# A change to a kernel

A Trainium2 kernel in raw Bass. Each change is traced through the code before it is run; then its result is given, and at the end why.

## The inputs

From the reference program:

~~~python
kernel_name = 'mk_xattn_seq_d1_seqx_r4_c5e457'
~~~

The reference program's inputs, by name, type and shape:

~~~text
x: float32 [4, 512, 512]
ctx_2048: float32 [4, 64, 512]
mask_Bx1xSxS2_ff0: float32 [4, 1, 512, 64]
L0_xattn_Wq: float32 [512, 512]
L0_xattn_bq: float32 [512]
L0_xattn_Wk: float32 [512, 128]
L0_xattn_bk: float32 [128]
L0_xattn_Wv: float32 [512, 128]
L0_xattn_bv: float32 [128]
L0_xattn_Wo: float32 [512, 512]
L0_xattn_bo: float32 [512]
L0_xattn_gamma: float32 [512]
L0_xattn_beta: float32 [512]
~~~

## The kernel

This version passes the check below. Parts that the changes do not touch are left out, as marked.

~~~python
from contextlib import ExitStack
import numpy as np
import concourse.bass as bass
from concourse import mybir
ALU = mybir.AluOpType
ACT = mybir.ActivationFunctionType
AX = mybir.AxisListType
F32 = mybir.dt.float32
F32R = mybir.dt.float32r
BF16 = mybir.dt.bfloat16
P = 128
B, L, S, D = 4, 512, 64, 512
NH, KVH = 32, 8
HD = D // NH
NC = D // P
HPC = NH // NC
KPC = KVH // NC
PAIRS = HPC // 2
GRP = NH // KVH
BLK = 32
NB = L // BLK
EPS = 1e-6
SCALE = 0.25
C_ID, C_HEAD = 0, P
C_HALF = C_HEAD + GRP
C_PART = C_HALF + 2
C_EARLY = C_PART + 1
C_MASK, C_SPREAD = C_EARLY, C_EARLY + P
C_MAX = C_SPREAD + NC * P
C_SUM = C_MAX + PAIRS * P
C_ALL = C_SUM + (NC + 2) * BLK
ITEMS = {
# ... lines 33 to 37 left out
BEFORE = len(ITEMS["lead"]) + len(ITEMS["first"])
PER_LOOP = len(ITEMS["loop"])
def item(b, name, part):
    at = ITEMS[part].index(name)
    if part == "lead":
        return at
    if part == "first":
        return len(ITEMS["lead"]) + at
    return PER_LOOP * b - PER_LOOP + BEFORE + at
def bank_of(name, part):
    return item(1, name, part) % 2
def cross_attention(nc, x_t, x_n, ctx_t, mask_t, wq, bq, wk, bk, wv, bv, wo, bo, gamma, beta, consts, out):
    with ExitStack() as ctx:
        def sb(name, shape, dt=F32):
            return ctx.enter_context(nc.sbuf_tensor(name, shape, dt))
        def sem(name):
            return ctx.enter_context(nc.semaphore(name))
        const = sb("const", [P, C_ALL])
        const_r = sb("const_r", [P, C_MAX - C_EARLY], F32R)
        ctx_sb = sb("ctx_sb", [P, NC, B * S])
        wk_sb = sb("wk_sb", [P, NC, P])
# ... lines 59 to 68 left out
        wo_lo = sb("wo_lo", [P, NC, D], F32R)
        xt_raw = sb("xt_raw", [P, NC, L])
        x_hi = sb("x_hi", [P, NC, L], F32R)
        x_lo = sb("x_lo", [P, NC, L], F32R)
        kt = sb("kt", [P, B * S])
        kt_hi = sb("kt_hi", [P, B * S], F32R)
# ... lines 75 to 105 left out
        ps_s = ctx.enter_context(nc.psum_tensor("ps_s", [P, PAIRS, L], F32))
        ps_o = ctx.enter_context(nc.psum_tensor("ps_o", [P, L], F32))
        ps_z = ctx.enter_context(nc.psum_tensor("ps_z", [P, L], F32))
        ps_w = ctx.enter_context(nc.psum_tensor("ps_w", [P, 2, L], F32))
        k_in = sem("k_in")
        early_in = sem("early_in")
        const_in = sem("const_in")
        bk_in = sem("bk_in")
        bq_in = sem("bq_in")
# ... lines 115 to 136 left out
        wo_lo_ready = sem("wo_lo_ready")
        x_hi_ready = sem("x_hi_ready")
        x_lo_ready = sem("x_lo_ready")
        k_ready = sem("k_ready")
        v_ready = sem("v_ready")
# ... lines 142 to 166 left out
        resid_done = sem("resid_done")
        stats_done = sem("stats_done")
        mean_done = sem("mean_done")
        gamma_done = sem("gamma_done")
        eps_done = sem("eps_done")
        rstd_done = sem("rstd_done")
        scaled = sem("scaled")
        y_ready = sem("y_ready")
        end_y_ready = sem("end_y_ready")
        pick = o_hi[:, 0:KVH * P // L, :].rearrange("p c n -> p (c n)")
        block = ctx.enter_context(nc.Block())
        def row(a):
            return a.rearrange("(o n) -> o n", o=1)
        @block.sync
        def _(sp):
            sp.dma_start(ctx_sb[:], ctx_t).then_inc(k_in, 16)
            sp.dma_start(const[:, 0:C_EARLY], consts[:, 0:C_EARLY]).then_inc(early_in, 16)
            sp.dma_start(bk_sb[:], bk).then_inc(bk_in, 16)
            for k in range(NC):
                sp.dma_start(xt_raw[:, k, :], x_t[0, k]).then_inc(x_in[k], 16)
            sp.dma_start(bq_sb[:], bq).then_inc(bq_in, 16)
            sp.dma_start(const[:, C_EARLY:C_ALL], consts[:, C_EARLY:C_ALL]).then_inc(const_in, 16)
            for h in range(2):
                sp.dma_start(mask_raw[h * S:(h + 1) * S, :], mask_t[0]).then_inc(mask_in, 16)
            sp.dma_start(wv_sb[:], wv.rearrange("(k p) n -> p k n", p=P)).then_inc(v_in, 16)
            sp.dma_start(bv_sb[:], row(bv).broadcast_to([P, P])).then_inc(v_in, 16)
            sp.dma_start(bo_sb[:], row(bo).broadcast_to([P, D])).then_inc(vec_in, 16)
            sp.dma_start(gamma_sb[:], row(gamma).broadcast_to([P, D])).then_inc(vec_in, 16)
            sp.dma_start(beta_sb[:], row(beta).broadcast_to([P, D])).then_inc(vec_in, 16)
            for t in range(NC):
                sp.dma_start(res_x[:, t, :], wo[t * P:(t + 1) * P, :]).then_inc(res_in[t], 16)
            def store(bt, t):
                sp.wait_ge(y_ready, 4 * bt + t + 1)
                sp.dma_start(out[bass.ds((bt * NC + t) * P, P), :], y[:, t, :]).then_inc(y_dma[t], 16)
            def load_next(b):
                sp.wait_ge(x_lo_ready, 4 * b + 4)
                for k in range(NC):
                    sp.dma_start(xt_raw[:, k, :], x_t[b + 1, k] if isinstance(b, int) else
                                 x_t[bass.ds(b + 1, 1), k].rearrange("o p n -> (o p) n")).then_inc(x_in[k], 16)
                sp.wait_ge(mask_ready, b + 1)
                for h in range(2):
                    sp.dma_start(mask_raw[h * S:(h + 1) * S, :], mask_t[b + 1] if isinstance(b, int) else
                                 mask_t[bass.ds(b + 1, 1)].rearrange("o p n -> (o p) n")).then_inc(mask_in, 16)
            def tails(b, part):
                if part == "last":
                    sp.wait_ge(x_lo_ready, 4 * b + 4)
                for t in range(NC):
                    if part == "first":
                        sp.wait_ge(wo_lo_ready, t + 1)
                    elif part == "loop":
                        sp.wait_ge(resid_done, 4 * b - 4 + t + 1)
                    place, loaded = (xt_raw, last_x_in) if part == "last" else (res_x, res_in)
                    sp.dma_start(place[:, t, :], x_n[bass.ds((b * NC + t) * P, P), :]).then_inc(loaded[t], 16)
                    if part == "loop":
                        store(b - 1, t)
                if part == "last":
                    for t in range(NC):
                        store(b - 1, t)
            load_next(0)
            tails(0, "first")
            with sp.Fori(1, B - 1) as b:
                load_next(b)
                tails(b, "loop")
            tails(B - 1, "last")
            for t in range(2):
                store(B - 1, t)
            for t in range(2, NC):
                sp.wait_ge(end_y_ready, t - 1)
                sp.dma_start(out[((B - 1) * NC + t) * P:((B - 1) * NC + t + 1) * P, :], y[:, t, :]).then_inc(y_dma[t], 16)
            for t in range(NC):
                sp.wait_ge(y_dma[t], 16 * (B + 1))
        @block.tensor
        def _(pe):
            mm = nc.tensor.matmul
            def q_item(b, c, bank, free=None, halfway=None):
                dst = ps_w[:, bank, :]
                if free:
                    pe.wait_ge(*free)
                for k in range(NC):
                    if halfway and k == 2:
                        halfway()
                    if c == 0:
                        if isinstance(b, int) and b == 0:
                            pe.wait_ge(wq_lo_ready, k + 1)
                        pe.wait_ge(x_lo_ready, 4 * b + k + 1)
                    wh = wq_hi[:, k, c * P:(c + 1) * P]
                    wl = wq_lo[:, k, c * P:(c + 1) * P]
                    mm(dst, wh, x_hi[:, k, :], start=k == 0, stop=False)
                    mm(dst, wh, x_lo[:, k, :], start=False, stop=False)
                    last = mm(dst, wl, x_hi[:, k, :], start=False, stop=k == NC - 1)
                last.then_inc(item_done, 1)
            def spread_item(bt, c, bank, free=None, second=0):
                pe.wait_ge(rsum_ready, bt + 1 + second)
                if free:
                    pe.wait_ge(*free)
                sel = const_r[:, C_SPREAD - C_EARLY + c * P:C_SPREAD - C_EARLY + (c + 1) * P]
                mm(ps_w[:, bank, :], sel, rsum_parts[:, second, :], start=True, stop=True).then_inc(item_done, 1)
            def out_products(dst, c, t, first=True):
                oh = o_hi[:, c, t * P:(t + 1) * P]
                ol = o_lo[:, c, t * P:(t + 1) * P]
                mm(dst, oh, wo_hi[:, c, :], start=first and c == 0, stop=False, skip_group_check=True)
                mm(dst, oh, wo_lo[:, c, :], start=False, stop=False, skip_group_check=True)
                return mm(dst, ol, wo_hi[:, c, :], start=False, stop=c == NC - 1, skip_group_check=True)
            def out_item(bt, t, bank, free=None):
                if free:
                    pe.wait_ge(*free)
                pe.wait_ge(o_lo_ready, 4 * bt + 4)
                for c in range(NC):
                    last = out_products(ps_w[:, bank, :], c, t)
                last.then_inc(item_done, 1)
            def scores(b, c):
# ... lines 278 to 282 left out
                for j in range(PAIRS):
# ... lines 284 to 288 left out
                    mm(ps_s[:, j, :], k_blk[:, 1, kv, g:g + 2, :], q, start=False, stop=False, skip_group_check=True)
                    last = mm(ps_s[:, j, :], const_r[:, C_MASK - C_EARLY:C_MASK - C_EARLY + P], mask_parts[:],
                              start=False, stop=True, skip_group_check=True)
                    if j % 2 == 1:
                        last.then_inc(scores_done, 1)
            def shift(b, c):
                if isinstance(b, int) and b == 0 and c == 0:
                    pe.wait_ge(neg_pick_ready, 1)
                pe.wait_ge(max_ready, 4 * b + c + 1)
                for j in range(PAIRS):
                    last = mm(ps_s[:, j, :], neg_pick[:, j * P:(j + 1) * P], max_rows[:],
                              start=False, stop=True, skip_group_check=True)
                    if j % 2 == 1:
                        last.then_inc(shifted, 1)
            def outputs(b, c):
                i = 4 * b + c
                pe.wait_ge(exp_done, 2 * i + 2)
                if not (isinstance(i, int) and i == 0):
                    pe.wait_ge(o_copied, i)
                if c == 0:
                    pe.wait_ge(v_ready, b + 1)
                for j in range(PAIRS):
                    mm(ps_o[BLK * j:BLK * (j + 1), :], v_blk[:, KPC * c + j // 2, :, :], probs[:, c % 2, j, :],
                       start=True, stop=True)
            def sums(b, c, split=False):
                if c == 0 and isinstance(b, int) and b == 0:
                    pe.wait_ge(v_copied, 2)
                elif c == 0:
                    pe.wait_ge(z_read, b)
                if split and c == 3:
                    pe.wait_ge(z_read, b + 1)
                rows = c + 2 if split and c >= 2 else c
                for j in range(PAIRS):
                    last = mm(ps_z[BLK * j:BLK * (j + 1), :], const[:, C_SUM + rows * BLK:C_SUM + (rows + 1) * BLK],
                              probs[:, c % 2, j, :], start=c == 0 or split and c == 3,
                              stop=c == NC - 1 or split and c == 2, skip_group_check=True)
                last.then_inc(pv_done, 1)
            def shift_with_values(b, c, before, split=False):
                last_step = (b, c - 1) if c else (b - 1, NC - 1)
                if before:
                    outputs(*last_step)
                shift(b, c)
                if not before:
                    outputs(*last_step)
                sums(*last_step, split)
            pe.wait_ge(k_in, 2 * 16)
            for k in range(NC):
                last = mm(ps_o[:, 0:B * S], wk_sb[:, k, :], ctx_sb[:, k, :], start=k == 0, stop=k == NC - 1)
            last.then_inc(kt_done, 1)
            def v_item(b):
                if b == 0:
                    pe.wait_ge(v_in, 2 * 16)
                if b == 2:
                    pe.wait_ge(v_copied, 1)
                for k in range(NC):
                    for h in range(2):
                        last = mm(ps_z[h * S:(h + 1) * S, b * P:(b + 1) * P], ctx_sb[:, k, b * S:(b + 1) * S],
                                  wv_sb[:, k, :], start=k == 0, stop=k == NC - 1)
                last.then_inc(v_done, 1)
            def replicate(half):
                for part, parts in enumerate((kt_hi, kt_lo)):
                    if half == 0:
                        pe.wait_ge(kt_split, part + 1)
                    elif part:
                        pe.wait_ge(rep_copied_d, 1)
                    else:
                        pe.wait_ge(rep_copied_a, 1)
                    for i in range(KVH // 2):
# ... lines 357 to 361 left out
            replicate(0)
            q_item(0, 0, bank_of("Q0", "lead"), halfway=lambda: replicate(1))
            pe.wait_ge(const_rounded, 1)
            pe.wait_ge(rep_copied_a, 2)
            pe.wait_ge(rep_copied_d, 2)
            def pair_of_steps(b, part):
                tail = part == "loop"
                if part == "lead":
                    v_item(0)
                    v_item(1)
                scores(b + 1, 0)
                q_item(b + 1, 1, bank_of("Q1", part), (resid_done, 4 * b - 2) if tail else None)
                if tail:
                    out_item(b - 1, 2, bank_of("O2", part))
                elif part == "lead":
                    v_item(2)
                if part == "lead":
                    shift(b + 1, 0)
                    v_item(3)
                else:
                    shift_with_values(b + 1, 0, before=not tail)
                scores(b + 1, 1)
                q_item(b + 1, 2, bank_of("Q2", part))
                if tail:
                    out_item(b - 1, 3, bank_of("O3", part), (resid_done, 4 * b - 1))
                if not tail:
                    shift_with_values(b + 1, 1, before=True)
                else:
                    shift(b + 1, 1)
                if part == "loop":
                    outputs(b + 1, 0)
                    spread_item(b, 0, bank_of("R0", part), (q_read, 4 * b + 7))
                    spread_item(b, 1, bank_of("R1", part), (resid_done, 4 * b))
                    sums(b + 1, 0)
                elif part == "first":
                    spread_item(b, 0, bank_of("R0", part))
                    spread_item(b, 1, bank_of("R1", part), (q_read, 4 * b + 7))
                if part != "lead":
                    spread_item(b, 2, bank_of("R2", part), (norm_done, 4 * b + 1))
                    spread_item(b, 3, bank_of("R3", part), (norm_done, 4 * b + 2))
            def iteration(b, part):
                tail = part != "first"
                scores(b, 2)
                q_item(b, 3, bank_of("Q3", part), (norm_done, 4 * b - 1) if tail else None)
                if tail:
                    out_item(b - 1, 0, bank_of("O0", part))
                shift_with_values(b, 2, before=not tail)
                scores(b, 3)
                if tail:
                    out_item(b - 1, 1, bank_of("O1", part))
                if part != "last":
                    q_item(b + 1, 0, bank_of("Q0", part), (resid_done, 4 * b - 3) if tail else None)
                else:
                    out_item(b - 1, 2, bank_of("O2", part), (resid_done, 4 * b - 3))
                shift_with_values(b, 3, before=not tail, split=part == "last")
                if part == "last":
                    out_item(b - 1, 3, bank_of("O3", part), (resid_done, 4 * b - 2))
                else:
                    pair_of_steps(b, part)
            pair_of_steps(-1, "lead")
            iteration(0, "first")
            pe.wait_ge(wo_lo_ready, NC)
            with pe.Fori(1, B - 1) as b:
# ... lines 425 to 427 left out
            def start_tile(t):
                pe.wait_ge(res_ready, 4 * b + t + 1)
                mm(ps_s[:, t, :], const[:, C_ID:C_ID + P], xt_raw[:, t, :], start=True, stop=False, skip_group_check=True)
            pe.wait_ge(exp_done, 8 * B)
            start_tile(0)
            outputs(b, 3)
            sums(b, 3, split=True)
            spread_item(b, 0, bank_of("R0", "last"), (resid_done, 4 * b - 1))
            spread_item(b, 1, bank_of("R1", "last"), (resid_done, 4 * b))
# ... lines 437 to 440 left out
            for c in range(NC):
                if c in (0, 3):
                    pe.wait_ge(end_lo_ready, 1 + c // 3)
                else:
                    pe.wait_ge(o_lo_ready, 4 * b + c)
                for t in range(NC):
                    last = out_products(ps_s[:, t, :], c, t, first=False)
                    if c == 3:
                        last.then_inc(last_out_done, 1)
                    if c == 2 and t == 0:
                        spread_item(b, 3, bank_of("R3", "last"), (norm_done, 4 * b + 2), second=1)
        @block.scalar
        def _(act):
# ... lines 454 to 457 left out
            def x_high(b, k):
                act.wait_ge(x_in[k], 16 * (b + 1))
                go(x_hi[:, k, :], xt_raw[:, k, :], ACT.Copy).then_inc(x_hi_ready, 1)
            def mask_round(b):
                act.wait_ge(mask_in, 32 * (b + 1))
                go(mask_parts[0:S, :], mask_raw[0:S, :], ACT.Copy)
                go(mask_rnd[S:P, :], mask_raw[S:P, :], ACT.Copy).then_inc(mask_rounded, 1)
            def q_high(b, c, n, bank):
                act.wait_ge(item_done, n + 1)
                for h in range(2):
                    r = slice(h * 64, h * 64 + 64)
                    go(q_parts[r, c % 2, h, :], ps_w[r, bank, :], ACT.Identity,
                       bias=bq_sb[r, c:c + 1]).then_inc(q_hi_done, 1)
            def exps(b, c):
                for g in range(2):
                    act.wait_ge(shifted, 2 * (4 * b + c) + g + 1)
                    go(probs[:, c % 2, 2 * g:2 * g + 2, :], ps_s[:, 2 * g:2 * g + 2, :], ACT.Exp).then_inc(exp_done, 1)
            def copy_out(b, c, again):
                act.wait_ge(pv_done, 4 * b + c + 1)
                if again:
                    act.wait_ge(o_lo_ready, 4 * b - 4 + c + 1)
                go(o_sb[:, c, :], ps_o[:], ACT.Copy).then_inc(o_copied, 1)
            def rsum_high(b):
                act.wait_ge(z_read, b + 1)
                go(rsum_hi[:, 0, :], rsum[:, 0, :], ACT.Copy).then_inc(rsum_hi_done, 1)
            def o_high(bt, c):
                act.wait_ge(norm_done, 4 * bt + c + 1)
                go(o_hi[:, c, :], o_sb[:, c, :], ACT.Copy).then_inc(o_hi_ready, 1)
            def scale(bt, t):
                act.wait_ge(gamma_done, 4 * bt + t + 1)
                act.wait_ge(rstd_done, 4 * bt + t + 1)
                go(y[:, t, :], y[:, t, :], ACT.Copy, scale=rstd[:, t:t + 1]).then_inc(scaled, 1)
            act.wait_ge(zeroed, 4)
            go(var_eps[:, 0:1], eps[:], ACT.Exp)
            act.wait_ge(early_in, 16)
            go(pick.rearrange("p (h o d) -> p h o d", h=KVH, d=HD),
               const[:, C_ID:C_ID + P].rearrange("p (h o d) -> p h o d", h=KVH, o=1).broadcast_to([P, KVH, P // HD, HD]),
               ACT.Copy).then_inc(pick_ready, 1)
            for k in range(NC):
                x_high(0, k)
            def copy_hi(half):
                act.wait_ge(rep_done, half + 1)
                kv = slice(half * KVH // 2, (half + 1) * KVH // 2)
                go(k_rep[:, :, 0, kv, :].rearrange("p b h s -> p h b s"),
                   ps_s[:, 0:2, :].rearrange("p k (e b s) -> p (k e) b s", e=2, b=B), ACT.Copy).then_inc(rep_copied_a, 1)
            copy_hi(0)
            act.wait_ge(const_in, 16)
            go(const_r[:], const[:, C_EARLY:C_MAX], ACT.Copy).then_inc(const_rounded, 1)
            copy_hi(1)
            mask_round(0)
            act.wait_ge(bq_in, 16)
            q_high(0, 0, item(0, "Q0", "lead"), bank_of("Q0", "lead"))
            go(neg_pick[:], const[:, C_MAX:C_MAX + PAIRS * P], ACT.Copy).then_inc(neg_pick_ready, 1)
            def pair_of_steps(b, part):
                tail = part == "loop"
                q_high(b + 1, 1, item(b, "Q1", part), bank_of("Q1", part))
                exps(b + 1, 0)
                if part != "lead":
                    copy_out(b, 3, again=tail)
                if tail:
                    scale(b - 1, 1)
                if part != "lead":
                    rsum_high(b)
                q_high(b + 1, 2, item(b, "Q2", part), bank_of("Q2", part))
                exps(b + 1, 1)
                if part != "lead":
                    o_high(b, 0)
                    o_high(b, 1)
                copy_out(b + 1, 0, again=part != "lead")
                if tail:
                    scale(b - 1, 2)
                if part != "lead":
                    o_high(b, 2)
                    o_high(b, 3)
                if tail:
                    scale(b - 1, 3)
            def iteration(b, part):
                tail = part != "first"
                q_high(b, 3, item(b, "Q3", part), bank_of("Q3", part))
                exps(b, 2)
                copy_out(b, 1, again=tail)
                if part != "last":
                    for k in range(NC):
                        x_high(b + 1, k)
                    act.wait_ge(scores_done, 8 * b + 8)
                    mask_round(b + 1)
                    q_high(b + 1, 0, item(b, "Q0", part), bank_of("Q0", part))
                exps(b, 3)
                copy_out(b, 2, again=tail)
                if tail:
                    scale(b - 1, 0)
                if part == "first":
                    for k in range(NC):
                        act.wait_ge(res_in[k], 16)
                        go(wo_hi[:, k, :], res_x[:, k, :], ACT.Copy).then_inc(wo_hi_ready, 1)
                if part != "last":
                    pair_of_steps(b, part)
            pair_of_steps(-1, "lead")
            iteration(0, "first")
            with act.Fori(1, B - 1) as b:
                iteration(b, "loop")
# ... lines 559 to 569 left out
        def _(dve):
            v = nc.vector
            def q_low(b, c, bank):
                for h in range(2):
                    r, o = slice(h * 64, h * 64 + 64), slice(64 - h * 64, 128 - h * 64)
                    dve.wait_ge(q_hi_done, 2 * (4 * b + c) + h + 1)
                    last = v.scalar_tensor_tensor(q_parts[o, c % 2, h, :], ps_w[r, bank, :], bq_sb[r, c:c + 1],
                                                  q_parts[r, c % 2, h, :].bitcast(F32), ALU.add, ALU.subtract)
                last.then_inc(q_read, 1)
            def maxima(b, c, tile=None):
                i = 4 * b + c
                cols = max_cols[:, :, 0:3 * PAIRS].rearrange("p n (j e) -> p j n e", e=3)
                for g in range(2):
                    dve.wait_ge(scores_done, 2 * i + g + 1)
                    if tile and g == 0:
                        dve.wait_ge(stats_done, 4 * tile[0] + tile[1] + 1)
                    v.tensor_reduce(blk_max[:, 2 * g:2 * g + 2, :], ps_s[:, 2 * g:2 * g + 2, :].rearrange(
                        "p j (n r) -> p j n r", r=BLK), AX.X, ALU.max, apply_transpose=True).then_inc(max_done, 1)
                    if tile and g == 0:
                        mean_of(tile[1])
                dve.wait_ge(max_done, 2 * i + 2)
                for h in range(2):
                    last = v.tensor_copy(oth_max[64 * h:64 * h + 32, :, :], blk_max[64 * h + 32:64 * h + 64, :, :])
                last.then_inc(oth_copied, 1)
                dve.wait_ge(oth_copied, i + 1)
                v.tensor_tensor(tok_max[:], blk_max[:], oth_max[:], ALU.max)
                v.tensor_tensor(cols[:, :, :, 0], blk_max[:], oth_max[:], ALU.max).then_inc(max_top_done, 1)
                dve.wait_ge(max_top_done, i + 1)
                v.tensor_tensor(max_rest[:], tok_max[:], cols[:, :, :, 0], ALU.subtract)
                v.tensor_tensor(cols[:, :, :, 1], tok_max[:], cols[:, :, :, 0], ALU.subtract).then_inc(max_mid_done, 1)
                dve.wait_ge(max_mid_done, i + 1)
                v.tensor_tensor(cols[:, :, :, 2], max_rest[:], cols[:, :, :, 1], ALU.subtract).then_inc(max_low_done, 1)
                dve.wait_ge(max_low_done, i + 1)
                v.transpose(max_rows[:], max_cols[:].rearrange("p n e -> p (n e)")).then_inc(max_ready, 1)
            def mask_low(b):
                dve.wait_ge(mask_rounded, b + 1)
                v.tensor_tensor(mask_parts[S:P, :], mask_raw[S:P, :], mask_rnd[S:P, :].bitcast(F32),
                                ALU.subtract).then_inc(mask_ready, 1)
            def reciprocals(b, tile=None, chunks=NC, second=0):
                dve.wait_ge(pv_done, 4 * b + chunks)
                if tile:
                    dve.wait_ge(stats_done, 4 * tile[0] + tile[1] + 1)
                v.reciprocal(rsum[:, second, :], ps_z[:]).then_inc(z_read, 1)
                if tile:
                    mean_of(tile[1])
            def round_reciprocals(b, second):
                dve.wait_ge(z_read, b + 1 + second)
                v.tensor_copy(rsum_hi[:, second, :], rsum[:, second, :]).then_inc(rsum_hi_done, 1)
            def split_reciprocals(b, second=0):
                dve.wait_ge(rsum_hi_done, b + 1 + second)
                v.scalar_tensor_tensor(rsum_parts[:, second, :], rsum_hi[:, second, :].bitcast(F32),
                                       const[:, C_PART:C_PART + 1], rsum[:, second, :],
                                       ALU.mult, ALU.add).then_inc(rsum_ready, 1)
            def end_low(b, c):
                dve.wait_ge(o_hi_ready, 4 * b + c + 1)
                v.tensor_tensor(o_lo[:, c, :], o_sb[:, c, :], o_hi[:, c, :].bitcast(F32), ALU.subtract).then_inc(end_lo_ready, 1)
            def normalise(b, c, part, tile=None):
                dve.wait_ge(item_done, item(b, f"R{c}", part) + 1)
                dve.wait_ge(o_copied, 4 * b + c + 1)
                if tile:
                    dve.wait_ge(stats_done, 4 * tile[0] + tile[1] + 1)
                v.tensor_tensor(o_sb[:, c, :], ps_w[:, bank_of(f"R{c}", part), :], o_sb[:, c, :],
                                ALU.mult).then_inc(norm_done, 1)
                if tile:
                    mean_of(tile[1])
            def residual(bt, t, part, tile=None):
                dve.wait_ge(item_done, item(bt + 1, f"O{t}", part) + 1)
                dve.wait_ge(res_ready, 4 * bt + t + 1)
                dve.wait_ge(y_dma[t], 16 * (bt + 1))
                if tile:
                    dve.wait_ge(stats_done, 4 * tile[0] + tile[1] + 1)
                v.tensor_tensor(y[:, t, :], ps_w[:, bank_of(f"O{t}", part), :], res_x[:, t, :], ALU.add).then_inc(resid_done, 1)
                if tile:
                    mean_of(tile[1])
            def statistics(bt, t):
                dve.wait_ge(resid_done, 4 * bt + t + 1)
                v.bn_stats(stats[:, t, :], y[:, t, :]).then_inc(stats_done, 1)
            def mean_of(t):
                v.bn_aggr(mean_var[:, t, :], stats[:, t, :]).then_inc(mean_done, 1)
            def times_gamma(bt, t, src=y):
                dve.wait_ge(mean_done, 4 * bt + t + 1)
                if src is not y:
                    dve.wait_ge(y_dma[t], 16 * (bt + 1))
                v.scalar_tensor_tensor(y[:, t, :], src[:, t, :], mean_var[:, t, 0:1], gamma_sb[:],
                                       ALU.subtract, ALU.mult).then_inc(gamma_done, 1)
            def wq_split(k):
                dve.wait_ge(y_dma[k], 16)
                v.tensor_copy(wq_hi[:, k, :], y[:, k, :]).then_inc(wq_hi_ready, 1)
                dve.wait_ge(wq_hi_ready, k + 1)
                v.tensor_tensor(wq_lo[:, k, :], y[:, k, :], wq_hi[:, k, :].bitcast(F32), ALU.subtract).then_inc(wq_lo_ready, 1)
            def copy_lo(half):
                dve.wait_ge(rep_done, half + 1)
                kv = slice(half * KVH // 2, (half + 1) * KVH // 2)
                v.tensor_copy(k_rep[:, :, 1, kv, :].rearrange("p b h s -> p h b s"),
                              ps_s[:, 2:4, :].rearrange("p k (e b s) -> p (k e) b s", e=2, b=B)).then_inc(rep_copied_d, 1)
            def v_copy(half):
                dve.wait_ge(v_done, 2 * half + 2)
                b = slice(2 * half, 2 * half + 2)
                v.tensor_tensor(v_rows[:, b, :], ps_z[:].rearrange("p (b n) -> p b n", b=B)[:, b, :],
                                bv_sb[:].rearrange("p (o n) -> p o n", o=1).broadcast_to([P, 2, P]), ALU.add).then_inc(v_copied, 1)
            wq_split(0)
            wq_split(1)
            dve.wait_ge(bk_in, 16)
            dve.wait_ge(kt_done, 1)
            v.tensor_scalar(kt[:], ps_o[:, 0:B * S], bk_sb[:], SCALE, ALU.add, ALU.mult).then_inc(kt_added, 1)
            dve.wait_ge(kt_added, 1)
            v.tensor_copy(kt_hi[:], kt[:]).then_inc(kt_split, 1)
            dve.wait_ge(kt_split, 1)
            v.tensor_tensor(kt_lo[:], kt[:], kt_hi[:].bitcast(F32), ALU.subtract).then_inc(kt_split, 1)
            wq_split(2)
            copy_lo(0)
            wq_split(3)
            copy_lo(1)
            dve.wait_ge(zeroed, 2)
            mask_low(0)
            q_low(0, 0, bank_of("Q0", "lead"))
            def pair_of_steps(b, part):
                tail = part == "loop"
                if part == "lead":
                    dve.wait_ge(v_in, 2 * 16)
                    v_copy(0)
                maxima(b + 1, 0, (b - 1, 1) if tail else None)
                q_low(b + 1, 1, bank_of("Q1", part))
                if part == "lead":
                    v_copy(1)
                if tail:
                    times_gamma(b - 1, 1)
                    residual(b - 1, 2, part)
                    statistics(b - 1, 2)
                if part != "lead":
                    reciprocals(b, (b - 1, 2) if tail else None)
                maxima(b + 1, 1)
                if part != "lead":
                    split_reciprocals(b)
                q_low(b + 1, 2, bank_of("Q2", part))
                if tail:
                    residual(b - 1, 3, part)
                if part != "lead":
                    normalise(b, 0, part)
                if tail:
                    statistics(b - 1, 3)
                if part != "lead":
                    normalise(b, 1, part)
                if tail:
                    times_gamma(b - 1, 2)
                if part != "lead":
                    normalise(b, 2, part, (b - 1, 3) if tail else None)
                    normalise(b, 3, part)
                if tail:
                    times_gamma(b - 1, 3)
            def iteration(b, part):
                tail = part != "first"
                maxima(b, 2)
                q_low(b, 3, bank_of("Q3", part))
                if tail:
                    residual(b - 1, 0, part)
                    statistics(b - 1, 0)
                maxima(b, 3, (b - 1, 0) if tail else None)
                if part == "first":
                    for k in (2, 3):
                        dve.wait_ge(x_hi_ready, 4 * b + 4 + k + 1)
                        dve.wait_ge(x_lo_ready, 4 * b + 4 + k)
                        v.tensor_tensor(x_lo[:, k, :], xt_raw[:, k, :], x_hi[:, k, :].bitcast(F32),
                                        ALU.subtract).then_inc(x_lo_ready, 1)
                if part != "last":
                    mask_low(b + 1)
                if tail:
                    residual(b - 1, 1, part)
                    times_gamma(b - 1, 0)
                if part != "last":
                    q_low(b + 1, 0, bank_of("Q0", part))
                if tail:
                    statistics(b - 1, 1)
                if part != "last":
                    pair_of_steps(b, part)
            pair_of_steps(-1, "lead")
            iteration(0, "first")
            with dve.Fori(1, B - 1) as b:
                iteration(b, "loop")
            iteration(B - 1, "last")
            b = B - 1
            reciprocals(b, (b - 1, 1), chunks=3)
            round_reciprocals(b, 0)
            split_reciprocals(b, 0)
            residual(b - 1, 2, "last")
            residual(b - 1, 3, "last")
            normalise(b, 0, "last")
            normalise(b, 1, "last")
            end_low(b, 0)
            statistics(b - 1, 2)
            normalise(b, 2, "last", (b - 1, 2))
            statistics(b - 1, 3)
            reciprocals(b, (b - 1, 3), second=1)
            round_reciprocals(b, 1)
            split_reciprocals(b, 1)
            times_gamma(b - 1, 1)
            normalise(b, 3, "last")
            times_gamma(b - 1, 2)
            end_low(b, 3)
            times_gamma(b - 1, 3)
            for t in range(NC):
                dve.wait_ge(last_out_done, t + 1)
                if t:
                    dve.wait_ge(stats_done, 4 * b + t)
                v.bn_stats(stats[:, t, :], ps_s[:, t, :]).then_inc(stats_done, 1)
                if t:
                    mean_of(t - 1)
                    times_gamma(b, t - 1, src=ps_s)
            dve.wait_ge(stats_done, 4 * b + 4)
            mean_of(3)
            times_gamma(b, 3, src=ps_s)
            for t in (2, 3):
                dve.wait_ge(scaled, 4 * b + t + 1)
                v.tensor_tensor(y[:, t, :], y[:, t, :], beta_sb[:], ALU.add).then_inc(end_y_ready, 1)
        @block.gpsimd
        def _(pool):
            gp = nc.gpsimd
            def k_blocks(b, c):
                kv = slice(KPC * c, KPC * (c + 1))
                head = const[:, C_HEAD:C_HEAD + GRP].rearrange("p (o g r) -> p o g r", o=1, r=1).broadcast_to([P, KPC, GRP, S])
                for part in range(2):
                    src = k_rep[:, b, part, kv, :] if isinstance(b, int) else \
                        k_rep[:, bass.ds(b, 1), part, kv, :].rearrange("p o h s -> p (o h) s")
                    last = gp.tensor_tensor(k_blk[:, part, kv, :, :],
                                            src.rearrange("p h (o s) -> p h o s", o=1).broadcast_to([P, KPC, GRP, S]),
                                            head, ALU.mult)
                last.then_inc(k_ready, 1)
            def v_blocks(b):
                src = v_rows[:, b, :] if isinstance(b, int) else v_rows[:, bass.ds(b, 1), :].rearrange("p o n -> p (o n)")
                half = const[:, C_HALF:C_HALF + 2].rearrange("p (o h r) -> p o h r", o=1, r=1).broadcast_to([P, KVH, 2, HD])
                gp.tensor_tensor(v_blk[:], src.rearrange("p (k o d) -> p k o d", k=KVH, o=1).broadcast_to([P, KVH, 2, HD]),
                                 half, ALU.mult).then_inc(v_ready, 1)
            def x_low(b, k):
                pool.wait_ge(x_hi_ready, 4 * b + k + 1)
                gp.tensor_tensor(x_lo[:, k, :], xt_raw[:, k, :], x_hi[:, k, :].bitcast(F32), ALU.subtract).then_inc(x_lo_ready, 1)
            def o_low(bt, c):
                pool.wait_ge(o_hi_ready, 4 * bt + c + 1)
                gp.tensor_tensor(o_lo[:, c, :], o_sb[:, c, :], o_hi[:, c, :].bitcast(F32), ALU.subtract).then_inc(o_lo_ready, 1)
            def add_bo(bt, t, place=res_x):
                if place is res_x:
                    pool.wait_ge(res_in[t], 16 * (bt + 2))
                else:
                    pool.wait_ge(last_x_in[t], 16)
                gp.tensor_tensor(place[:, t, :], place[:, t, :], bo_sb[:], ALU.add).then_inc(res_ready, 1)
            def inv_std(bt, t):
                m = 4 * bt + t + 1
                pool.wait_ge(mean_done, m)
                gp.tensor_tensor(var_eps[:, t:t + 1], mean_var[:, t, 1:2], eps[:], ALU.add).then_inc(eps_done, 1)
                pool.wait_ge(eps_done, m)
                gp.tensor_tensor(rstd[:, t:t + 1], var_eps[:, t:t + 1], neg_half[:], ALU.pow).then_inc(rstd_done, 1)
            def add_beta(bt, t):
                pool.wait_ge(scaled, 4 * bt + t + 1)
                gp.tensor_tensor(y[:, t, :], y[:, t, :], beta_sb[:], ALU.add).then_inc(y_ready, 1)
# ... lines 823 to 840 left out
            def blocks(b, c):
                pool.wait_ge(scores_done, 8 * b + 2 * c + 2)
                k_blocks(b + 1, c)
            def pair_of_steps(b, part):
                tail = part == "loop"
                blocks(b, 2)
                if tail:
                    inv_std(b - 1, 1)
                    add_beta(b - 1, 1)
                pool.wait_ge(pv_done, 4 * b + 4)
                v_blocks(b + 1)
                if tail:
                    inv_std(b - 1, 2)
                blocks(b, 3)
                o_low(b, 0)
                if tail:
                    inv_std(b - 1, 3)
                for c in range(1, NC):
                    o_low(b, c)
                if tail:
                    add_beta(b - 1, 2)
                    add_beta(b - 1, 3)
            def iteration(b, part):
                tail = part != "first"
                if tail:
                    add_bo(b - 1, 0)
                    add_bo(b - 1, 1)
                if part != "last":
                    blocks(b, 0)
                if part != "last":
                    for k in range(NC if tail else 2):
                        x_low(b + 1, k)
                    blocks(b, 1)
                if tail:
                    add_bo(b - 1, 2)
                    add_bo(b - 1, 3)
                    inv_std(b - 1, 0)
                if part == "last":
                    for t in range(NC):
                        add_bo(b, t, xt_raw)
                if tail:
                    add_beta(b - 1, 0)
                else:
                    for k in range(NC):
                        pool.wait_ge(wo_hi_ready, k + 1)
                        gp.tensor_tensor(wo_lo[:, k, :], res_x[:, k, :], wo_hi[:, k, :].bitcast(F32),
                                         ALU.subtract).then_inc(wo_lo_ready, 1)
                if part != "last":
                    pair_of_steps(b, part)
            iteration(0, "first")
            with pool.Fori(1, B - 1) as b:
                iteration(b, "loop")
            iteration(B - 1, "last")
            b = B - 1
            inv_std(b - 1, 1)
            o_low(b, 1)
            inv_std(b - 1, 2)
            o_low(b, 2)
            inv_std(b - 1, 3)
            for t in (1, 2, 3):
                add_beta(b - 1, t)
            inv_std(b, 0)
            inv_std(b, 1)
            add_beta(b, 0)
            inv_std(b, 2)
            add_beta(b, 1)
            inv_std(b, 3)
def constants():
    c = np.zeros((P, C_ALL), np.float32)
    r = np.arange(P)
    c[r, C_ID + r] = 1
    for j in range(PAIRS):
        for h in range(2):
            for part in range(3):
                c[64 * h + 3 * j + part, C_MAX + j * P + 64 * h:C_MAX + j * P + 64 * (h + 1)] = -1
    for part in range(2):
        for h in range(2):
            c[part * S + np.arange(S), C_MASK + h * S + np.arange(S)] = 1
    for chunk in range(NC):
        for pair in range(PAIRS):
            for h in range(2):
                row, col = BLK * pair + 2 * chunk + h, BLK * pair + HD * h
                for part in range(2):
                    c[row + HPC * part, C_SPREAD + chunk * P + col:C_SPREAD + chunk * P + col + HD] = 1
        for m in range(BLK):
            head = slice(S * (m % 2), S * (m % 2 + 1))
            if m % 8 // 2 == chunk:
                c[head, C_SUM + chunk * BLK + m] = 1
            if m % 8 // 2 >= NC - 2:
                c[head, C_SUM + NC * BLK + m] = 1
            c[head, C_SUM + (NC + 1) * BLK + m] = 1
    for g in range(GRP):
        c[:, C_HEAD + g] = (r % 64) // HD == g
    c[:, C_PART] = np.where(r % BLK // HPC == 1, -1, 0)
    for h in range(2):
        c[:, C_HALF + h] = r // S == h
    return c
def kernel(x, ctx_2048, mask_Bx1xSxS2_ff0, L0_xattn_Wq, L0_xattn_bq, L0_xattn_Wk, L0_xattn_bk, L0_xattn_Wv,
# ... lines 939 to 942 left out
    arrays = {
# ... lines 944 to 956 left out
        "beta": np.asarray(L0_xattn_beta),
        "consts": constants(),
    }
    arrays = {name: np.ascontiguousarray(a) for name, a in arrays.items()}
    nc = bacc.Bacc("TRN2", target_bir_lowering=False, num_devices=1)
    args = {name: nc.dram_tensor(name, a.shape, mybir.dt.from_np(a.dtype), kind="ExternalInput").ap()
            for name, a in arrays.items()}
    out = nc.dram_tensor("out", (B * L, D), F32, kind="ExternalOutput").ap()
# ... lines 965 to 968 left out
~~~

## The check

Each version is built for the chip and then run in the instruction-level simulator with its race detector on. The run must end, and the outputs must be finite and agree with the reference within bounds. A version can fail by a data race, a semaphore race, a deadlock, NaN or inf, wrong values, a read of memory that it has not written, or a refusal by the build. The simulator fills memory that was never written with NaN and refuses most reads of bytes that still belong to an earlier tile.

## Change 1, to the kernel above

~~~diff
--- before.py
+++ after.py
@@ -185,9 +185,9 @@
             for k in range(NC):
                 sp.dma_start(xt_raw[:, k, :], x_t[0, k]).then_inc(x_in[k], 16)
             sp.dma_start(bq_sb[:], bq).then_inc(bq_in, 16)
-            sp.dma_start(const[:, C_EARLY:C_ALL], consts[:, C_EARLY:C_ALL]).then_inc(const_in, 16)
             for h in range(2):
                 sp.dma_start(mask_raw[h * S:(h + 1) * S, :], mask_t[0]).then_inc(mask_in, 16)
+            sp.dma_start(const[:, C_EARLY:C_ALL], consts[:, C_EARLY:C_ALL]).then_inc(const_in, 16)
             sp.dma_start(wv_sb[:], wv.rearrange("(k p) n -> p k n", p=P)).then_inc(v_in, 16)
             sp.dma_start(bv_sb[:], row(bv).broadcast_to([P, P])).then_inc(v_in, 16)
             sp.dma_start(bo_sb[:], row(bo).broadcast_to([P, D])).then_inc(vec_in, 16)
@@ -228,10 +228,9 @@
                 load_next(b)
                 tails(b, "loop")
             tails(B - 1, "last")
-            for t in range(2):
-                store(B - 1, t)
-            for t in range(2, NC):
-                sp.wait_ge(end_y_ready, t - 1)
+            store(B - 1, 0)
+            for t in range(1, NC):
+                sp.wait_ge(end_y_ready, t)
                 sp.dma_start(out[((B - 1) * NC + t) * P:((B - 1) * NC + t + 1) * P, :], y[:, t, :]).then_inc(y_dma[t], 16)
             for t in range(NC):
                 sp.wait_ge(y_dma[t], 16 * (B + 1))
@@ -390,9 +389,9 @@
                     shift(b + 1, 1)
                 if part == "loop":
                     outputs(b + 1, 0)
+                    sums(b + 1, 0)
                     spread_item(b, 0, bank_of("R0", part), (q_read, 4 * b + 7))
                     spread_item(b, 1, bank_of("R1", part), (resid_done, 4 * b))
-                    sums(b + 1, 0)
                 elif part == "first":
                     spread_item(b, 0, bank_of("R0", part))
                     spread_item(b, 1, bank_of("R1", part), (q_read, 4 * b + 7))
@@ -501,10 +500,10 @@
                 go(k_rep[:, :, 0, kv, :].rearrange("p b h s -> p h b s"),
                    ps_s[:, 0:2, :].rearrange("p k (e b s) -> p (k e) b s", e=2, b=B), ACT.Copy).then_inc(rep_copied_a, 1)
             copy_hi(0)
+            mask_round(0)
             act.wait_ge(const_in, 16)
             go(const_r[:], const[:, C_EARLY:C_MAX], ACT.Copy).then_inc(const_rounded, 1)
             copy_hi(1)
-            mask_round(0)
             act.wait_ge(bq_in, 16)
             q_high(0, 0, item(0, "Q0", "lead"), bank_of("Q0", "lead"))
             go(neg_pick[:], const[:, C_MAX:C_MAX + PAIRS * P], ACT.Copy).then_inc(neg_pick_ready, 1)
@@ -679,9 +678,9 @@
             wq_split(2)
             copy_lo(0)
             wq_split(3)
+            mask_low(0)
             copy_lo(1)
             dve.wait_ge(zeroed, 2)
-            mask_low(0)
             q_low(0, 0, bank_of("Q0", "lead"))
             def pair_of_steps(b, part):
                 tail = part == "loop"
@@ -706,11 +705,9 @@
                     residual(b - 1, 3, part)
                 if part != "lead":
                     normalise(b, 0, part)
+                    normalise(b, 1, part)
                 if tail:
                     statistics(b - 1, 3)
-                if part != "lead":
-                    normalise(b, 1, part)
-                if tail:
                     times_gamma(b - 1, 2)
                 if part != "lead":
                     normalise(b, 2, part, (b - 1, 3) if tail else None)
@@ -725,12 +722,6 @@
                     residual(b - 1, 0, part)
                     statistics(b - 1, 0)
                 maxima(b, 3, (b - 1, 0) if tail else None)
-                if part == "first":
-                    for k in (2, 3):
-                        dve.wait_ge(x_hi_ready, 4 * b + 4 + k + 1)
-                        dve.wait_ge(x_lo_ready, 4 * b + 4 + k)
-                        v.tensor_tensor(x_lo[:, k, :], xt_raw[:, k, :], x_hi[:, k, :].bitcast(F32),
-                                        ALU.subtract).then_inc(x_lo_ready, 1)
                 if part != "last":
                     mask_low(b + 1)
                 if tail:
@@ -756,16 +747,18 @@
             normalise(b, 0, "last")
             normalise(b, 1, "last")
             end_low(b, 0)
+            reciprocals(b, second=1)
+            round_reciprocals(b, 1)
+            normalise(b, 2, "last")
+            split_reciprocals(b, 1)
             statistics(b - 1, 2)
-            normalise(b, 2, "last", (b - 1, 2))
+            times_gamma(b - 1, 1)
+            normalise(b, 3, "last", (b - 1, 2))
             statistics(b - 1, 3)
-            reciprocals(b, (b - 1, 3), second=1)
-            round_reciprocals(b, 1)
-            split_reciprocals(b, 1)
-            times_gamma(b - 1, 1)
-            normalise(b, 3, "last")
+            dve.wait_ge(stats_done, 4 * b)
+            end_low(b, 3)
+            mean_of(3)
             times_gamma(b - 1, 2)
-            end_low(b, 3)
             times_gamma(b - 1, 3)
             for t in range(NC):
                 dve.wait_ge(last_out_done, t + 1)
@@ -778,7 +771,7 @@
             dve.wait_ge(stats_done, 4 * b + 4)
             mean_of(3)
             times_gamma(b, 3, src=ps_s)
-            for t in (2, 3):
+            for t in (1, 2, 3):
                 dve.wait_ge(scaled, 4 * b + t + 1)
                 v.tensor_tensor(y[:, t, :], y[:, t, :], beta_sb[:], ALU.add).then_inc(end_y_ready, 1)
         @block.gpsimd
@@ -868,7 +861,7 @@
                 if part != "last":
                     blocks(b, 0)
                 if part != "last":
-                    for k in range(NC if tail else 2):
+                    for k in range(NC):
                         x_low(b + 1, k)
                     blocks(b, 1)
                 if tail:
@@ -903,7 +896,6 @@
             inv_std(b, 1)
             add_beta(b, 0)
             inv_std(b, 2)
-            add_beta(b, 1)
             inv_std(b, 3)
 def constants():
     c = np.zeros((P, C_ALL), np.float32)
~~~

### Trace

1. The diff, in order.
   - SP prologue: the `mask_raw` loads (`mask_in`) go ahead of the late `const` load (`const_in`).
   - SP epilogue: only tile 0 goes through `store`. Tiles 1 to 3 wait for `end_y_ready` 1, 2, 3.
   - PE loop part: `sums(b + 1, 0)` (`ps_z`, `pv_done`) goes ahead of spreads R0 and R1 (`ps_w`).
   - ACT prologue: `mask_round(0)` goes ahead of the `const_in` wait.
   - DVE prologue: `mask_low(0)` goes ahead of `copy_lo(1)` and the `zeroed` wait.
   - DVE `pair_of_steps`: `normalise(b, 1)` goes ahead of `statistics(b - 1, 3)`.
   - DVE "first": the two `x_lo` subtractions are removed. Pool now does all four.
   - DVE tail: the second reciprocal moves up, and `mean_of(2)` moves from `normalise(b, 2)` to `normalise(b, 3)`. `mean_of(3)` becomes a separate call behind a `stats_done` wait.
   - DVE/Pool end: the beta add for tile 1 moves to DVE (`end_y_ready`), and `add_beta(b, 1)` leaves Pool.

2. Mask prologue: can the new order stall? SP has no wait before these DMAs. `mask_round(0)` waits `mask_in` 32, which the two loads give. `mask_low(0)` waits `mask_rounded` 1. Ahead of it on ACT are `copy_hi(0)` (`rep_done` 1) and the `x_high(0, k)`. `replicate(0)` needs `kt_split` 1 and 2, both earlier on DVE. `replicate(1)` needs `rep_copied_a` 1 and `rep_copied_d` 1, and `copy_lo(0)` also precedes `mask_low(0)` on DVE. No cycle.

3. Does `mask_low(0)` need the `zeroed` 2 that it now precedes? It reads `mask_raw[S:P]` (DMA) and `mask_rnd[S:P]` (ACT), both under `mask_rounded`, and writes `mask_parts[S:P]`. The memsets behind `zeroed` are not printed. ACT waited `zeroed` 4 before `mask_round(0)`, and DVE waits on an increment made by `mask_round(0)`, so memsets counted in those four come first anyway.

4. Early sums in the loop, b = 1. `sums(2, 0)` waits `z_read` 2, given by `reciprocals(1)`, which needs `pv_done` 8 from `sums(1, 3)`, issued inside `shift_with_values(2, 0)`. Before `reciprocals(1)`, DVE has `residual(0, 2)`, whose O2 item was issued earlier on PE. No wait there needs R0 or R1. The overwrite of `ps_z` follows its read. b = 2 is the same, with `z_read` 3 and `pv_done` 12.

5. `normalise(b, 1)` ahead of `statistics(b - 1, 3)`, b = 1: R1 waits `resid_done` 4, and `residual(0, 3)` precedes on DVE. R0 waits `q_read` 11, given by `q_low(2, 2)`, also earlier. `normalise(b, 2)` still follows `statistics(b - 1, 3)`, so its `stats_done` 4 can be met.

6. `x_lo` in "first". The removed waits were `x_hi_ready` 7, 8 and `x_lo_ready` 6, 7. Pool's `x_low(1, k)` waits `x_hi_ready` 5 + k, so k = 2, 3 wait 7 and 8. ACT makes those increments after `q_high(0, 3)` waited on item Q3, so PE has finished with the old `x_lo`. All `x_lo_ready` increments now come from one engine, up to 8, which `load_next(1)` needs. Pool's `blocks(0, 1)` comes after them and feeds only `scores(1, 1)`, later than `q_item(1, 0)`. Nothing circular.

7. DVE tail, with b = 3, so b - 1 = 2. `mean_done` on entry: the loop gives four per trip (`maxima(b, 3)`, `maxima(b + 1, 0)`, `reciprocals(b)`, `normalise(b, 2)`), so 8 after b = 1, 2. `iteration(3, "last")` gives 9 in `maxima(3, 3, (2, 0))`. `reciprocals(3, (2, 1), chunks=3)` gives 10.

8. DVE then runs `round_reciprocals(b, 0)`, `split_reciprocals(b, 0)`, `residual(2, 2)`, `residual(2, 3)`, `normalise(3, 0)`, `normalise(3, 1)`, `end_low(3, 0)`, `reciprocals(b, second=1)` (no tile), `round_reciprocals(b, 1)`, `normalise(b, 2, "last")` (no tile), `split_reciprocals(b, 1)`, `statistics(2, 2)` and `times_gamma(2, 1)`, which needs `mean_done` 10 and has it. The next mean is inside `normalise(b, 3, "last", (b - 1, 2))`.

9. Who needs mean 11 before that? `normalise` opens with `dve.wait_ge(item_done, item(b, f"R{c}", part) + 1)`. Only after that wait and the multiply does it reach `mean_of(tile[1])`. So `mean_done` 11 requires R3 complete.

10. R3 on PE: `if c == 2 and t == 0: spread_item(b, 3, ...)`. At the top of that c, `pe.wait_ge(o_lo_ready, 4 * b + c)` waits 14. `o_lo_ready` is incremented only in `o_low`, four per batch: 12 from batches 0 to 2, 13 by `o_low(3, 1)`, 14 by `o_low(3, 2)`.

11. Pool's tail begins with `inv_std(b - 1, 1)`, `o_low(b, 1)`, `inv_std(b - 1, 2)`, `o_low(b, 2)`, four calls untouched by the diff. `inv_std(2, 2)` starts with `pool.wait_ge(mean_done, m)`, m = 4·2 + 2 + 1 = 11. Pool cannot pass it to issue `o_low(3, 2)`.

12. Closing the chain: DVE at `normalise(3, 3)` waits for R3, PE at c = 2 waits `o_lo_ready` 14, Pool at `inv_std(2, 2)` waits `mean_done` 11, and DVE gives that only after R3. Could another increment break it? `mean_done` is incremented only in `mean_of`, and every later call follows on the same DVE stream. `end_low` increments `end_lo_ready`, not `o_lo_ready`. In the version before, `normalise(b, 2, "last", (b - 1, 2))` waited for R2 only, ahead of c = 2, so mean 11 came first.

13. Could unprinted lines matter? PE lines 437 to 440 precede the c loop, whose R3 call is printed. ACT's tail is not printed, but it can supply neither `mean_done` nor `o_lo_ready` by the printed helpers. The `ITEMS` table is not printed; the R3 wait must name R3's own increment, since that is the last item on PE.

14. Remaining places. `mean_of(3)` follows `stats_done` 12 and would give 12. The tile 1 beta add waits `scaled` 14, and SP matches it with `end_y_ready` 1; `store(3, 0)` needs `y_ready` 13, i.e. 12 plus `add_beta(3, 0)`. These counts agree, though execution would not get there.

15. Weighing: the earlier moves close on their waits. The three-engine cycle among DVE, PE and Pool in the tail depends on no timing, and no fault was found ahead of it. The forecast is that the run stops in the last batch with DVE, PE and Pool waiting on each other.

Verdict before the run: it deadlocks (chance of passing: 3 in 100).

### Result

The version deadlocked.

~~~text
DeadlockException: Deadlock detected!
simulate(): machine quiescent with 24 timeline(s) still parked — deadlock:
  core 0 I-1098: parked on SemWait { wait: SyncWait { sync_type: semaphore, id: 166, ant_name: Some("o_lo_ready"), wait_mode: sem_ge_imm, wait_value: Some(14), wait_reg: None }, receive_overhead_ns: 29 }
  core 0 I-1432: parked on SemWait { wait: SyncWait { sync_type: semaphore, id: 164, ant_name: Some("norm_done"), wait_mode: sem_ge_imm, wait_value: Some(16), wait_reg: None }, receive_overhead_ns: 8 }
  core 0 I-1960: parked on SemWait { wait: SyncWait { sync_type: semaphore, id: 160, ant_name: Some("item_done"), wait_mode: sem_ge_imm, wait_value: Some(44), wait_reg: None }, receive_overhead_ns: 11 }
  core 0 I-225: parked on SemWait { wait: SyncWait { sync_type: semaphore, id: 176, ant_name: Some("y_ready"), wait_mode: sem_ge_imm, wait_value: Some(10), wait_reg: None }, receive_overhead_ns: 0 }
  core 0 I-2275: parked on SemWait { wait: SyncWait { sync_type: semaphore, id: 171, ant_name: Some("mean_done"), wait_mode: sem_ge_imm, wait_value: Some(11), wait_reg: None }, receive_overhead_ns: 35 }
[cut]
~~~

## Trying a fix

Step 12 found this cycle: DVE waits for `item_done` 44 (R3), PE for `o_lo_ready` 14 and Pool for `mean_done` 11. ACT's `norm_done` 16 and SP's `y_ready` 10 follow from it. Mean 11 must precede R3's wait, behind `stats_done` 11.

~~~diff
--- before.py
+++ after.py
@@ -754,5 +754,7 @@
             statistics(b - 1, 2)
             times_gamma(b - 1, 1)
-            normalise(b, 3, "last", (b - 1, 2))
+            dve.wait_ge(stats_done, 4 * b - 1)
+            mean_of(2)
+            normalise(b, 3, "last")
             statistics(b - 1, 3)
             dve.wait_ge(stats_done, 4 * b)
~~~

`statistics(2, 2)` gives `stats_done` 11, so `mean_of(2)` gives mean 11 before R3. Pool then reaches `o_low(3, 2)`, PE issues R3, and mean 12 still follows. `end_low(3, 3)` now precedes `times_gamma(2, 2)`; ACT's unprinted tail could order these badly, but its park at `norm_done` 16 shows `o_high(3, 3)` reached without gamma 11. A race hidden by the deadlock is the remaining, smaller risk. Chance of passing: 90 in 100.

The patched version passed the check.

The pass bears out the ring and shows that no hidden fault stops the simulated run; the patched version was not run on a chip. The patch cures the fault, giving up the placement of mean 11 behind `normalise(b, 3)`. "Mean 11 must precede R3's wait" is too strong: by the printed waits, issuing `o_low(b, 2)` before `inv_std(b - 1, 2)` would also open the ring. That the park shows `o_high(3, 3)` reached rests on ACT's unprinted tail.

## Why change 1 failed

The rule comes from the code: on in-order streams, a wait cannot be met by an increment that stands behind it in the ring. Pool issued `inv_std(b - 1, 2)` ahead of `o_low(b, 2)` before the change as well. What protected it was `normalise(b, 2, "last", (b - 1, 2))`, which gave the mean after R2's wait. A chip would hang too (not run): the Trainium skill's page on debugging hangs names unsatisfiable semaphore waits as a cause.

The trace in hindsight. The forecast was right, and steps 9 to 12 decided it. The count of 10 means on entry, the 13 from `o_low(3, 1)`, and the `z_read`, `q_read` and `end_y_ready` values all recount correctly.

Step 12's remark that R2 came before `c = 2` rests on the omitted lines 437 to 440. Step 13 left the R3 number open because `ITEMS` is not printed; counting the PE calls gives 3 + 8 + 24 + 9 items, with R2 taken to stand in those omitted lines, and the reported 44 agrees. Step 3 rested partly on memsets that are not printed. The patched version keeps the change's other moves, so the doubts of steps 2 to 6 and 14 are settled for the simulator.

To carry over. When a side job such as `mean_of` is moved behind a later wait on one engine, take every consumer of its semaphore and list what that consumer's engine issues afterwards; check that the later wait does not depend on any of it.
